# A change to a kernel

A Trainium2 kernel in raw Bass. Each change is traced through the code before it is run; then its result is given, and at the end why.

## The inputs

From the reference program:

~~~python
kernel_name = 'mk_adaln_d1_jaxref_r8_2f5bc7'
~~~

The reference program's inputs, by name, type and shape:

~~~text
L0_attn_x: float32 [16, 256, 128]
L0_attn_W_DQ: float32 [128, 32]
L0_attn_W_UQ: float32 [32, 128]
L0_attn_W_QR: float32 [32, 64]
L0_attn_W_DKV: float32 [128, 32]
L0_attn_W_UK: float32 [32, 128]
L0_attn_W_UV: float32 [32, 128]
L0_attn_W_KR: float32 [128, 4]
L0_attn_W_O: float32 [128, 128]
L0_ffn_norm_weight: float32 [128]
L0_ffn_router_weight: float32 [8, 128]
L0_ffn_gate_up_weight: float32 [8, 704, 128]
L0_ffn_down_weight: float32 [8, 128, 352]
L0_ffn_residual_alpha: float32 []
L0_c: float32 [16, 128]
L0_wmod: float32 [128, 768]
~~~

## The kernel

This version passes the check below. Parts that the changes do not touch are left out, as marked.

~~~python
import math
import numpy as np
import concourse.bass as bass
from concourse import mybir
from contextlib import ExitStack
B, S, D = 16, 256, 128
P = 128
T = S // P
H, DH, DR, DL = 16, 8, 4, 32
DQK = DH + DR
E, HID = 8, 352
HW = 3 * P
NT = B * T
NTOK = B * S
SG = 8
STATS_AFTER = {-1: 1, 0: 2, 1: 3}
LN_EPS, RMS_EPS = 1e-5, 1e-6
SCALE = 1.0 / math.sqrt(DQK)
E_HI = float(np.exp(np.float32(80.0) * np.float32(SCALE)))
E_LO = float(np.exp(np.float32(-80.0) * np.float32(SCALE)))
RG = 4
NQ = H // RG
ROWS = DH + 4 * DR
GROUP = 32
RR = H * DR + 3 * DR
STAGES = (-3, -2, -1, 0, 1, 2, 3)
VW = 32
HALF = 16
QBLK = NTOK // P + 1
QROWS = QBLK * P
DUMMY = E * QBLK
NBLK = (2 * NTOK) // P + E - 1
EARLY = 12
FIRST = 37
assert FIRST <= (EARLY * 2 * S - E * (P - 1)) // P
PAYW = D + 3
PADID = 1 << 20
C_ID, C_UT, C_ONE, C_MASK, C_TRIG = 0, 128, 256, 384, 512
C_IOTA = C_TRIG + 2 * S
C_BASE0 = C_IOTA + E
C_IDS = C_BASE0 + E
C_BLK = C_IDS + 4 * B
C_PAD = C_BLK + 1
CW = C_PAD + PAYW
W_DQ, W_DKV, W_UQR = 0, 128, 256
W_UKV = W_UQR + H * (DH + DR)
W_KR = W_UKV + 2 * H * DH
W_O = W_KR + 3 * DR
W_R = W_O + D
W_NW = W_R + E
W_AL = W_NW + 1
W_CT = W_AL + 1
WW = W_CT + B
F_Q, F_R = 0, 128
F_K = F_R + RR
F_V = F_K + 128
FW = F_V + 128
def adaln_kernel(nc, x, consts, wsmall, wmod, gup, down, out):
    fp32, bf16 = mybir.dt.float32, mybir.dt.bfloat16
    i32, u32 = mybir.dt.int32, mybir.dt.uint32
    ALU, ACT, AX = mybir.AluOpType, mybir.ActivationFunctionType, mybir.AxisListType
    queue = nc.dram_tensor("queue", [(DUMMY + 1) * P, PAYW], fp32).ap()
    ydram = nc.dram_tensor("ydram", [2 * NTOK, D], fp32).ap()
    qdram = nc.dram_tensor("qdram", [2, ROWS, RG, NQ, S], fp32).ap()
    kdram = nc.dram_tensor("kdram", [2, DH, RG, NQ, S], fp32).ap()
    krope = nc.dram_tensor("krope", [2, 4 * DR, NQ, S], fp32).ap()
    modrow = nc.dram_tensor("modrow", [B, 4 * D], fp32).ap()
    ctx = ExitStack()
    with ctx:
        def sb(name, shape, dt=fp32):
            return ctx.enter_context(nc.sbuf_tensor(name, shape, dt))
        def sem(name):
            return ctx.enter_context(nc.semaphore(name))
# ... lines 74 to 77 left out
        gu = sb("gu", [P, E * 2 * HID])
        dn = sb("dn", [P, E * 3 * D])
# ... lines 80 to 138 left out
        SC = ctx.enter_context(nc.psum_tensor("SC", [P, RG, 512], fp32))
        OB, FA, FB, BK = (ctx.enter_context(nc.psum_tensor(n, [P, 512], fp32)) for n in ("OB", "FA", "FB", "BK"))
# ... lines 141 to 154 left out
        DMA = 16
        def need(eng, sm, value):
            if isinstance(value, int) and value <= 0:
                return
            eng.wait_ge(sm, value)
        def apart(eng):
            eng.wait_ge(s["cst_in"], DMA)
        def schedule(emit):
            for i in range(-3, B):
                emit(i, *[0 <= i - behind < B for behind in STAGES])
        def batches(i):
            return [i - behind for behind in STAGES]
        def par(b):
            return b % 2
        def half(b):
            return b // 2
        def xtile(b, t=0, n=T):
            return slice((b * T + t) * D, (b * T + t + n) * D)
        def col(b):
            return slice(b, b + 1)
        NE1 = E - 1
        XBUF = 12
        DEEP = 3
# ... lines 178 to 181 left out
        padi = sb("padi", [1, E], i32)
        wrow = sb("wrow", [P, E])
        ge = sb("ge", [P, E])
        gw = sb("gw", [P, NE1])
        bf_ = sb("bf_", [P, 4])
        bi = sb("bi", [P, 2, 2], i32)
        done = sb("done", [P, E])
        ends = sb("ends", [P, E])
        xb = sb("xb", [P, XBUF, PAYW])
        xTs = sb("xTs", [P, DEEP, P])
        sg = sb("sg", [P, 2, HW])
        hidT = sb("hidT", [P, DEEP, HW])
        wgu = sb("wgu", [P, 2, 2, HW])
        ysb = sb("ysb", [P, XBUF, D])
        gba = stq[:, :, :, :].rearrange("p a j n -> p (a j n)").rearrange("p (b d) -> p b d", d=D)
        NCH = 8
        TCH = NT // NCH
        ybuf = [pt[:, 2 * n:2 * n + 2, :, :].rearrange("p j i c -> p (j i c)") for n in range(2)]
        GUB, XP, YP = (SC[:, 0:2, :], SC[:, 2:4, :]), FA, OB
        SUMS = {1: FA, 3: FB, 5: BK, 7: OB}
        names2 = """table_step table_ready pad_ready padded z_wgu wgu_ready gba_in xt_done xts_ready gu_done
            sg_ready hid_ready y_done y_ready yin0 yin1 yin2 yin3 yin4 yin5 yin6 yin7
            sum0 sum1 sum2 sum3 out_done""".split()
        s.update({n: sem(n) for n in names2})
        xb_in = [sem(f"xb_in{n}") for n in range(XBUF)]
        yscat = [sem(f"yscat{n}") for n in range(XBUF)]
        def slot(b):
            return b % XBUF
        def uses(b):
            return b // XBUF
        REGS = 4
        def listed(b, kind):
            j, part = (b, 0) if b < FIRST else (b - FIRST, 1)
            return bi[j:j + 1, part, kind:kind + 1]
        def expert_registers(eng):
            experts = [eng.alloc_register(f"expert{n}") for n in range(REGS)]
            def load(b):
                if b >= NBLK:
                    return
                if b in (0, FIRST):
                    need(eng, s["table_ready"], 1 + (b == FIRST))
                eng.reg_load([experts[b % REGS]], listed(b, 0))
            def expert(b):
                return nc.snap(experts[b % REGS]).with_bounds(min_val=0, max_val=E - 1)
            return load, expert
        block = ctx.enter_context(nc.Block())
        @block.sync
        def _(sp):
            xv = x.rearrange("b (t p) d -> p (b t) d", p=P)
            xs = xall[:, :].rearrange("p (n d) -> p n d", d=D)
            sp.dma_start(xs[:, 0:8, :], xv[:, 0:8, :]).then_inc(s["x_in0"], DMA)
            sp.dma_start(ws[:, :], wsmall).then_inc(s["ws_in"], DMA)
            sp.dma_start(wm[:, :], wmod).then_inc(s["wm_in"], DMA)
            sp.dma_start(cst[:, :], consts).then_inc(s["cst_in"], DMA)
            for n in range(1, 4):
                sp.dma_start(xs[:, 8 * n:8 * n + 8, :], xv[:, 8 * n:8 * n + 8, :]).then_inc(s["x_in"], DMA)
            sp.dma_start(gu[:, :], gup).then_inc(s["w_in"], DMA)
            sp.wait_ge(s["mrow_ready"], 1)
            sp.dma_start(modrow, mrow[:, :]).then_inc(s["modrow_out"], DMA)
# ... lines 241 to 243 left out
            def load_bc(a):
                apart(sp)
                need(sp, s["h2_ready"], a - 1)
                src = modrow[col(a), 0:3 * D].to_broadcast([P, 3 * D])
                sp.dma_start(bc[:, par(a), :], src).then_inc(bc_in[par(a)], DMA)
            def section(dram, f, first, rows):
                return dram[par(f)][first:first + rows].rearrange("r i j n -> (r i j) n")
            def keys_out(f):
                need(sp, s["cont_ready"], f + 1)
                need(sp, stk_in[par(f)], half(f) * (DMA * 2 * RG))
                sp.dma_start(section(kdram, f, 0, DH), cont[:, par(f), 1, :]).then_inc(s["k_out"], DMA)
                need(sp, s["rope_ready"], f + 1)
                for c in range(2):
                    rows = krope[par(f)][2 * DR * c:2 * DR * (c + 1)]
                    src = rope[H * DR + DR * c:H * DR + DR * c + 2 * DR, par(f), c:c + 1, :]
                    sp.dma_start(rows, src.to_broadcast([2 * DR, NQ, S])).then_inc(s["k_out"], DMA)
            def queries_out(f):
                need(sp, stq_in[par(f)], half(f) * (DMA * RG))
                sp.dma_start(section(qdram, f, 0, DH), cont[:, par(f), 0, :]).then_inc(s["q_out"], DMA)
                for n in range(2):
                    rows = section(qdram, f, DH + 2 * DR * n, 2 * DR).rearrange("(c p) n -> p c n", c=2)
                    sp.dma_start(rows, rope[0:H * DR, par(f), :, :]).then_inc(s["q_out"], DMA)
            def keys_in(v):
                need(sp, s["k_out"], 3 * DMA * (v + 1))
                need(sp, s["sc_done"], NQ * v - NQ)
                for i in range(RG):
                    sp.dma_start(stk[GROUP * i:GROUP * i + DH, par(v), :, :], kdram[par(v)][:, i])\
                      .then_inc(stk_in[par(v)], DMA)
                    sp.dma_start(stk[GROUP * i + DH:GROUP * i + ROWS, par(v), :, :], krope[par(v)])\
                      .then_inc(stk_in[par(v)], DMA)
            def stack(dram, dst, arrived, written, f):
                need(sp, s[written], 3 * DMA * (f + 1))
                need(sp, s["sc_done"], NQ * f - NQ)
                for i in range(RG):
                    sp.dma_start(dst[GROUP * i:GROUP * i + ROWS, par(f), :, :], dram[par(f)][:, i])\
                      .then_inc(arrived[par(f)], DMA)
            def emit(i, pre, front, vproj, attn, back, norm, route):
# ... lines 281 to 290 left out
                if 4 <= i < 8:
                    part = slice((i - 4) * (E // 4) * (3 * D), (i - 3) * (E // 4) * (3 * D))
                    sp.dma_start(dn[:, part], down[:, part]).then_inc(s["w_in"], DMA)
            schedule(emit)
            def load(b):
                _, rows = nc.values_load_multi_w_load_instructions(
                    listed(b, 1), engines=[mybir.EngineType.SP], min_val=0, max_val=DUMMY * P)
                need(sp, yscat[slot(b)], uses(b) * DMA)
                sp.dma_start(xb[:, slot(b), :], queue[bass.ds(rows[0], P), :]).then_inc(xb_in[slot(b)], DMA)
            def pad(e):
                _, rows = nc.values_load_multi_w_load_instructions(
                    padi[0:1, e:e + 1], engines=[mybir.EngineType.SP], min_val=0, max_val=DUMMY * P - P)
                sp.dma_start(queue[bass.ds(rows[0], P), :], cst[:, C_PAD:C_PAD + PAYW]).then_inc(s["padded"], DMA)
            def queues_begun():
                sp.wait_ge(scat[0], EARLY // 2 * 4 * DMA)
                sp.wait_ge(scat[1], EARLY // 2 * 4 * DMA)
            def queues_written():
                sp.wait_ge(scat[0], B // 2 * 4 * DMA)
                sp.wait_ge(scat[1], B // 2 * 4 * DMA)
                sp.wait_ge(s["dummy_out"], DMA)
                sp.wait_ge(s["padded"], E * DMA)
            sp.wait_ge(s["table_ready"], 1)
            queues_begun()
            for b in range(3):
                load(b)
            load_bc(B - 1)
            for b in range(3, 22):
                load(b)
            sp.wait_ge(s["pad_ready"], 1)
            for e in range(E):
                load(22 + e)
# ... lines 322 to 325 left out
            gb_rows = modrow[:, 3 * D:4 * D].rearrange("(o b) d -> o b d", o=1)
            sp.dma_start(gba[:, :, :], gb_rows.to_broadcast([P, B, D])).then_inc(s["gba_in"], DMA)
            sp.wait_ge(s["table_ready"], 2)
            queues_written()
            for b in range(FIRST, NBLK):
                load(b)
            for n in range(XBUF):
                sp.wait_ge(yscat[n], (NBLK - n + XBUF - 1) // XBUF * DMA)
            yv = ydram.rearrange("(k n p) d -> p k n d", p=P, k=2)
            ov = out.rearrange("b (t p) d -> p (b t) d", p=P)
# ... lines 336 to 346 left out
        def _(pe):
# ... lines 348 to 350 left out
            mm(OB[:, 0:B], wm[:, 0:D], scT[:, :], start=True, stop=True)
            mm(OB[:, B:2 * B], wm[:, D:2 * D], scT[:, :], start=True, stop=True).then_inc(s["mod_done"], 1)
            mm(BK[0:B, 0:4 * D], scT[:, :], wm[:, 2 * D:6 * D], start=True, stop=True).then_inc(s["mod_done"], 1)
            pe.wait_ge(s["cst_in"], DMA)
            def fold():
                pe.wait_ge(s["ws_in"], DMA)
                mm(FA[:, 0:F_K - 3 * DR], ws[0:DL, W_DQ:W_DQ + P], ws[0:DL, W_UQR:W_UKV], start=True, stop=True)
                mm(FB[:, 0:2 * H * DH], ws[0:DL, W_DKV:W_DKV + P], ws[0:DL, W_UKV:W_KR], start=True, stop=True)\
                    .then_inc(s["fold_done"], 1)
            fold()
            def scores(a, j):
                if j == 0:
                    need(pe, stq_in[par(a)], (half(a) + 1) * (DMA * RG))
                    need(pe, stk_in[par(a)], (half(a) + 1) * (DMA * 2 * RG))
                need(pe, s["exp_done"], NQ * a + j)
                for kt in range(T):
                    for i in range(RG):
                        at_ = slice(GROUP * i, GROUP * i + ROWS)
                        last = mm(SC[:, i, kt * S:S + kt * P], stk[at_, par(a), j, kt * P:(kt + 1) * P],
                                  stq[at_, par(a), j, kt * P:S], start=True, stop=True)
                last.then_inc(s["sc_done"], 1)
            def modulation_left():
                pe.wait_ge(s["modt_ready"], 1)
                pe.wait_ge(s["mrow_ready"], 1)
                pe.wait_ge(s["bf_ready"], 2)
            def values(a, j):
                need(pe, s["clip_done"], NQ * a + (j + 1))
                if j == 0:
                    need(pe, s["v_ready"], a + 1)
                    need(pe, s["o_ready"], a)
                    if a == 0:
                        modulation_left()
                g, hf = j // 2, j % 2
                for kt in range(T):
                    for i in range(RG):
                        n = hf * (H // 2) + g * RG + i
                        last = mm(OB[VW * i:VW * i + VW, g * S + kt * P:(g + 1) * S],
                                  va[:, par(a), kt, n * VW:(n + 1) * VW], pt[:, j, i, kt * S:S + kt * P],
                                  start=(kt == 0 and hf == 0), stop=(kt == 1 and hf == 1))
                last.then_inc(s["pv_done"], 1)
            def ranks(q):
                need(pe, s["tot_ready"], q + 1)
                R = FB[:, 0:3 * E]
                mm(R[:, 0:E], ut_bf[:, :], tot[:, 0:E], start=True, stop=True)
                mm(R[:, E:2 * E], ut_bf[:, :], tot[:, E:2 * E], start=True, stop=False)
                mm(R[:, E:2 * E], one_bf[:, :], tot[:, 0:E], start=False, stop=True)
                mm(R[:, 2 * E:3 * E], one_bf[:, :], tot[:, 0:E], start=True, stop=False)
                mm(R[:, 2 * E:3 * E], one_bf[:, :], tot[:, E:2 * E], start=False, stop=True)\
                    .then_inc(s["rank_done"], 1)
            def outputs_back(r):
                need(pe, s["o_ready"], r + 1)
                need(pe, s["x2_ready"], r)
                for t in range(T):
                    for n in range(2):
                        last = nc.tensor.transpose(BK[:, (2 * t + n) * P:(2 * t + n + 1) * P],
                                                   ot[:, n, t * P:(t + 1) * P], ident)
                last.then_inc(s["ot_done"], 1)
            def normed_across(u, bank):
                need(pe, s["h2_ready"], u + 1)
                need(pe, s["h2ts_ready"], u)
                for t in range(T):
                    last = nc.tensor.transpose(bank[:, t * P:(t + 1) * P], h2[:, t, :], ident)
                last.then_inc(s["h2t_done"], 1)
            def attended_across(r):
                need(pe, s["norm_done"], r + 1)
                for t in range(T):
                    last = nc.tensor.transpose(BK[:, t * P:(t + 1) * P], at[:, t, :], ident)
                last.then_inc(s["at_done"], 1)
            def logits(u):
                need(pe, s["h2ts_ready"], u + 1)
                for t in range(T):
                    last = mm(FB[:, t * E:(t + 1) * E], h2Ts[:, t * P:(t + 1) * P],
                              ws[:, W_R:W_R + E], start=True, stop=True)
                last.then_inc(s["lg_done"], 1)
            def project(r):
                need(pe, s["ats_ready"], r + 1)
                need(pe, s["wog_ready"], r + 1)
                for t in range(T):
                    last = mm(BK[:, S + t * D:S + (t + 1) * D], aTs[:, t * P:(t + 1) * P], wog[:, :],
                              start=True, stop=True)
                last.then_inc(s["wo_done"], 1)
            def across(b):
                need(pe, xb_in[slot(b)], (uses(b) + 1) * DMA)
                need(pe, s["xts_ready"], b)
                if b == 0:
                    need(pe, s["h2ts_ready"], B - 2)
                nc.tensor.transpose(XP[:, 0:P], xb[:, slot(b), 0:D], ident).then_inc(s["xt_done"], 1)
            def emit(i, pre, front, vproj, attn, back, norm, route):
                g, f, v, a, r, u, q = batches(i)
# ... lines 440 to 495 left out
                if norm:
                    if vproj:
                        need(pe, s["v_ready"], v + 1)
                    else:
                        need(pe, s["bank_free"], q + 1)
                    logits(u)
                if back:
                    project(r)
                if attn:
                    values(a, 1)
            schedule(emit)
            load_expert, expert = expert_registers(pe)
            def gate_up(b):
                need(pe, s["wgu_ready"], b + 1)
                need(pe, s["xts_ready"], b + 1)
                need(pe, s["hid_ready"], b - 1)
                if b == 0:
                    need(pe, s["exp_done"], NQ * B)
                for n in range(2):
                    for c in range(3):
                        last = mm(GUB[b % 2][:, n, c * P:(c + 1) * P], wgu[:, b % 2, n, c * P:(c + 1) * P],
                                  xTs[:, b % DEEP, :], start=True, stop=True)
                last.then_inc(s["gu_done"], 1)
            def down_(b):
                need(pe, s["hid_ready"], b + 1)
                need(pe, s["y_ready"], b)
                if b == 0:
                    need(pe, s["o_ready"], B)
                e = expert(b)
                for n in range(3):
                    last = mm(YP[:, 0:D], hidT[:, b % DEEP, n * P:(n + 1) * P],
                              dn[:, bass.ds(e * (3 * D) + n * D, D)], start=(n == 0), stop=(n == 2))
                last.then_inc(s["y_done"], 1)
            def last_batches(n):
                if n == 0:
                    outputs_back(15)
                if n == 1:
                    need(pe, s["bank_free"], 14)
                    normed_across(14, FB)
                if n == 2:
                    attended_across(15)
                if n == 3:
                    project(15)
                    logits(14)
                if n == 5:
                    ranks(14)
                if n == 8:
                    need(pe, s["bank_free"], 15)
                    normed_across(15, FB)
                if n == 9:
                    logits(15)
                if n == 11:
                    ranks(15)
# ... lines 549 to 574 left out
        def _(act):
            af = nc.scalar.activation
            act.wait_ge(s["ws_in"], DMA)
            af(scT[:, :], ws[:, W_CT:W_CT + B], ACT.Silu).then_inc(s["sil_ready"], 1)
            def exps(a, j):
                need(act, s["sc_done"], NQ * a + (j + 1))
                need(act, s["pv_done"], NQ * a + (j - 3))
                af(pt[:, j, :, 0:S + P], SC[:, :, 0:S + P], ACT.Exp, scale=SCALE).then_inc(s["exp_done"], 1)
            def copy_out(r):
                need(act, s["pv_done"], NQ * r + NQ)
                need(act, s["ot_done"], r)
                af(ot[:, :, :].rearrange("p g n -> p (g n)"), OB[:, :], ACT.Copy).then_inc(s["o_ready"], 1)
            def normalise(g):
                groups = {0: 1, SG // T: 2, SG // T + 2: NT // SG}
                if g in groups:
                    act.wait_ge(s["shift1_ready"], groups[g])
                need(act, s["xT_done"], g)
                for t in range(T):
                    cols = slice(g * T + t, g * T + t + 1)
                    last = af(xn[:, t * D:(t + 1) * D], xall[:, xtile(g, t, 1)], ACT.Identity,
                              scale=rstd1[:, cols], bias=shift1[:, cols])
                last.then_inc(s["xn_ready"], 1)
            def odds(q):
                need(act, s["dif_ready"], q + 1)
                af(ex[:, par(q), :], dif[:, par(q), :], ACT.Exp).then_inc(s["ex_ready"], 1)
            def squares(u):
                need(act, s["h2_ready"], u + 1)
                need(act, s["ve3_ready"], u)
                for t in range(T):
                    need(act, s["ss_ready"], 2 * u + t)
                    af(sqj[:, :], h2[:, t, :], ACT.Square, scale=D ** -0.5, accum_out=ss[:, t:t + 1])\
                        .then_inc(s["ss_ready"], 1)
            def normed_in(u, bank):
                need(act, s["h2t_done"], u + 1)
                need(act, s["lg_done"], u)
                af(h2Ts[:, :], bank[:, 0:S], ACT.Copy).then_inc(s["h2ts_ready"], 1)
            def attended_in(r):
                need(act, s["at_done"], r + 1)
                need(act, s["wo_done"], r)
                af(aTs[:, :], BK[:, 0:S], ACT.Copy).then_inc(s["ats_ready"], 1)
            def queue_rows(u):
                need(act, s["rstd3_ready"], u + 1)
                need(act, scat[par(u)], half(u) * (DMA * 4))
                for t in range(T):
                    last = af(pl[:, par(u), t, :, 0:D], h2[:, t:t + 1, :].to_broadcast([P, 2, D]), ACT.Copy,
                              scale=rstd3[:, t:t + 1])
                last.then_inc(s["pl_ready"], 1)
            load_expert, expert = expert_registers(act)
            def scaled(b):
                need(act, s["gu_done"], b - 1)
                af(wgu[:, b % 2, :, 0:HID],
                   gu[:, bass.ds(expert(b) * (2 * HID), 2 * HID)].rearrange("p (n h) -> p n h", n=2), ACT.Copy,
                   scale=ws[:, W_NW:W_NW + 1]).then_inc(s["wgu_ready"], 1)
            def gates(b):
                need(act, s["gu_done"], b + 1)
                need(act, s["hid_ready"], b - 1)
                af(sg[:, b % 2, :], GUB[b % 2][:, 0, 0:HW], ACT.Silu).then_inc(s["sg_ready"], 1)
            def emit(i, pre, front, vproj, attn, back, norm, route):
                g, f, v, a, r, u, q = batches(i)
                if front:
                    if i == -2:
                        act.wait_ge(s["modt_ready"], 1)
                    need(act, s["xT_done"], f + 1)
                    need(act, s["v_done"], f - 1)
                    af(hT[:, par(f), :], FA[:, 0:S], ACT.Identity, scale=ca1T[:, col(f)], bias=saT[:, col(f)])\
                        .then_inc(s["hT_ready"], 1)
                if attn:
# ... lines 642 to 648 left out
                if front:
                    need(act, s["cont_done"], f + 1)
                    need(act, s["q_out"], 3 * DMA * (f - 1))
                    need(act, s["k_out"], 3 * DMA * (f - 1))
                    af(cont[:, par(f), :, :].rearrange("p c n -> p (c n)"), FA[:, :], ACT.Copy)\
                        .then_inc(s["cont_ready"], 1)
                if route:
# ... lines 656 to 660 left out
                if vproj:
                    if i == -1:
                        act.wait_ge(s["z_va"], 2)
                    need(act, s["v_done"], v + 1)
                    need(act, s["pv_done"], NQ * v - NQ)
                    for hf in range(2):
                        cols = slice(hf * (H // 2) * VW, (hf + 1) * (H // 2) * VW)
                        dst = va[:, par(v), :, cols].rearrange("p t (h w) -> p t h w", w=VW)
                        last = af(dst[:, :, :, hf * HALF:hf * HALF + DH],
                                  FB[:, 0:S].rearrange("p (t f h v) -> p t f h v", t=T, f=2, v=DH)[:, :, hf], ACT.Copy)
                    last.then_inc(s["v_ready"], 1)
                if norm:
                    normed_in(u, FA)
                if a == B - 1:
                    act.wait_ge(s["w_in"], 5 * DMA)
                    act.wait_ge(s["z_wgu"], 1)
                    load_expert(0)
                    load_expert(1)
                    scaled(0)
                if back:
                    attended_in(r)
                if a == B - 1:
                    scaled(1)
                if attn:
                    exps(a, 3)
                if norm:
                    queue_rows(u)
            schedule(emit)
            def last_batches(n):
                if n == 1:
                    squares(14)
                    normed_in(14, FB)
                if n == 2:
                    attended_in(15)
                if n == 3:
                    queue_rows(14)
                if n == 8:
                    squares(15)
                    normed_in(15, FB)
                if n == 13:
                    queue_rows(15)
# ... lines 702 to 713 left out
        def _(dve):
            V = nc.vector
            tt, ts, stt, cp = V.tensor_tensor, V.tensor_scalar, V.scalar_tensor_tensor, V.tensor_copy
            def stats(m):
# ... lines 718 to 725 left out
                tt(dm1[:, :], st[:, :, 1], st[:, :, 4], ALU.subtract)
                tt(va_, st[:, :, 2], st[:, :, 5], ALU.add).then_inc(s["stat_step"], 1)
                need(dve, s["stat_step"], m * 2 + 1)
                ts(me, me, -0.5, None, ALU.mult)
# ... lines 730 to 756 left out
            for src, dst in ((0, 0), (3, 3)):
# ... lines 758 to 765 left out
                stt(out=mrow[:, dst * D:(dst + 1) * D], in0=mabs[:, :], scalar=0.5, in1=msgn[:, :],
                    op0=ALU.max, op1=ALU.mult).then_inc(s["mod_step" if dst == 0 else "mrow_ready"], 1)
                step += 3
            def clip(a, j):
                need(dve, s["exp_done"], NQ * a + (j + 1))
                diag = pt[:, j, :, :].rearrange("p i (n c) -> p (i n) c", c=2 * P)[:, :, 0:P]
                mask = cst[:, C_MASK:C_MASK + P].rearrange("p (o c) -> p o c", o=1).to_broadcast([P, 2 * RG, P])
                stt(out=diag, in0=diag, scalar=E_LO, in1=mask, op0=ALU.max, op1=ALU.min)
                off = pt[:, j, :, P:2 * P]
                ts(off, off, E_LO, E_HI, ALU.max, ALU.min).then_inc(s["clip_done"], 1)
            def residual(u):
                need(dve, s["ve2_ready"], u)
                need(dve, s["wo_done"], u + 1)
                tt(xall[:, xtile(u)], BK[:, S:S + T * D], xall[:, xtile(u)], ALU.add).then_inc(s["x2_ready"], 1)
            def second_stats(u):
                need(dve, s["x2_ready"], u + 1)
                for t in range(T):
                    last = V.bn_stats(st2[:, t, :], xall[:, xtile(u, t, 1)])
                last.then_inc(s["st2_ready"], 1)
                need(dve, s["st2_ready"], u + 1)
                for t in range(T):
                    last = V.bn_aggr(mv2[:, t, :], st2[:, t, :])
                last.then_inc(s["mv2_ready"], 1)
            def centre(u):
                need(dve, s["mv2_ready"], u + 1)
                need(dve, bc_in[par(u)], (half(u) + 1) * DMA)
                for t in range(T):
                    last = stt(out=t1[:, t, :], in0=xall[:, xtile(u, t, 1)], scalar=mv2[:, t, 0:1],
                               in1=bc[:, par(u), D:2 * D], op0=ALU.subtract, op1=ALU.mult)
                last.then_inc(s["t1_ready"], 1)
            def modulate(u):
                need(dve, s["t1_ready"], u + 1)
                need(dve, s["rstd2_ready"], u + 1)
                need(dve, s["pl_ready"], u)
                for t in range(T):
                    last = stt(out=h2[:, t, :], in0=t1[:, t, :], scalar=rstd2[:, t:t + 1],
                               in1=bc[:, par(u), 2 * D:3 * D], op0=ALU.mult, op1=ALU.add)
                last.then_inc(s["h2_ready"], 1)
# ... lines 804 to 823 left out
            def places(q):
                need(dve, s["rank_done"], q + 1)
                rank = FB[:, 0:3 * E]
                tt(pos[:, :, :], rank[:, 0:T * E].rearrange("p (t e) -> p t e", e=E),
                   base[:, :].rearrange("p (o e) -> p o e", o=1).to_broadcast([P, T, E]), ALU.add)\
                    .then_inc(s["pos_ready"], 1)
            def counts(q):
                need(dve, s["pos_ready"], q + 1)
                tt(base[:, :], FB[:, 2 * E:3 * E], base[:, :], ALU.add).then_inc(s["bank_free"], 1)
            def margins(q):
                need(dve, s["ex_ready"], q - 1)
                need(dve, s["rstd3_ready"], q + 1)
                need(dve, s["mx_ready"], q + 1)
                for t in range(T):
                    last = stt(out=dif[:, par(q), t:t + 1], in0=mx[:, t, 1:2], scalar=mx[:, t, 0:1],
                               in1=rstd3[:, t:t + 1], op0=ALU.subtract, op1=ALU.mult)
                last.then_inc(s["dif_ready"], 1)
            def own_places(q):
                need(dve, s["oh_ready"], q + 1)
                tt(pd[:, :, :, :], oh[:, par(q), :, :, :],
                   pos[:, :, :].rearrange("p t (o e) -> p t o e", o=1).to_broadcast([P, T, 2, E]), ALU.mult)\
                    .then_inc(s["pd_ready"], 1)
            heads = BK[:, :].rearrange("p (m w) -> p m w", w=HALF)
            def sums(r):
                need(dve, s["ot_done"], r + 1)
                need(dve, s["at_done"], r)
                V.reciprocal(rden[:, :], heads[:, :, DH]).then_inc(s["rden_ready"], 1)
            def attended(r):
                need(dve, s["rden_ready"], r + 1)
                tt(at[:, :, :].rearrange("p t (m w) -> p (t m) w", w=DH), heads[:, :, 0:DH],
                   rden[:, :].rearrange("p (m o) -> p m o", o=1).to_broadcast([P, T * H, DH]), ALU.mult)\
                    .then_inc(s["norm_done"], 1)
            def shares(q):
                need(dve, s["ex_ready"], q + 1)
                ts(den[:, :], ex[:, par(q), :], 1.0, None, ALU.add).then_inc(s["den_ready"], 1)
# ... lines 859 to 871 left out
            def chain(ins):
                steps[0] += 1
                ins.then_inc(s["table_step"], 1)
                dve.wait_ge(s["table_step"], steps[0])
            J = cst[:, C_BLK:C_BLK + 1]
            def block_ends():
                chain(V.tensor_tensor_scan(bend[:, :], cst[:, C_ONE:C_ONE + E], nbf[:, :], 0.0, ALU.mult, ALU.add))
                chain(ts(wrow[:, :], nbf[:, :], -1.0, float(QBLK), ALU.mult, ALU.add))
            def block_experts():
                chain(ts(ge[:, :], bend[:, :], J, None, ALU.is_le))
                chain(V.tensor_reduce(bf_[:, 0:1], ge[:, 0:NE1], AX.X, ALU.add))
            def block_rows():
                chain(tt(gw[:, :], ge[:, 0:NE1], wrow[:, 0:NE1], ALU.mult))
                chain(V.tensor_reduce(bf_[:, 1:2], gw[:, :], AX.X, ALU.add))
            def first_counts():
                dve.wait_ge(s["bank_free"], EARLY)
                chain(tt(cnti[:, :], base[:, :], cst[:, C_BASE0:C_BASE0 + E], ALU.subtract))
            def first_blocks():
                chain(ts(cnti[:, :], cnti[:, :], P.bit_length() - 1, None, ALU.arith_shift_right))
                chain(cp(nbf[:, :], cnti[:, :]))
            def first_table():
                cp(bi[:, 0, 0:1], bf_[:, 0:1])
                ts(bi[:, 0, 1:2], bf_[:, 1:2], J, float(P), ALU.add, ALU.mult).then_inc(s["table_ready"], 1)
            def first_done():
                chain(ts(ends[:, :], bend[:, :], float(FIRST), None, ALU.min))
                cp(done[:, 0:1], ends[:, 0:1])
                chain(tt(done[:, 1:E], ends[:, 1:E], ends[:, 0:NE1], ALU.subtract))
            def left_counts():
                chain(ts(cnti[:, :], cnt[:, :], float(P - 1), None, ALU.add))
                chain(ts(cnti[:, :], cnti[:, :], P.bit_length() - 1, None, ALU.arith_shift_right))
            def left_blocks():
                chain(cp(nbf[:, :], cnti[:, :]))
                chain(tt(nbf[:, :], nbf[:, :], done[:, :], ALU.subtract))
            def left_weights():
                chain(tt(ends[:, 0:NE1], done[:, 1:E], done[:, 0:NE1], ALU.subtract))
                chain(tt(wrow[:, 0:NE1], wrow[:, 0:NE1], ends[:, 0:NE1], ALU.add))
            def left_rows():
                chain(ts(bf_[:, 1:2], bf_[:, 1:2], done[:, 0:1], J, ALU.add, ALU.add))
                chain(ts(bf_[:, 2:3], bf_[:, 1:2], -1.0, float(DUMMY), ALU.mult, ALU.add))
            def left_table():
                chain(stt(out=bf_[:, 3:4], in0=bf_[:, 2:3], scalar=ge[:, NE1:E], in1=bf_[:, 1:2],
                          op0=ALU.mult, op1=ALU.add))
                cp(bi[:, 1, 0:1], bf_[:, 0:1])
                ts(bi[:, 1, 1:2], bf_[:, 3:4], float(P), None, ALU.mult).then_inc(s["table_ready"], 1)
            def taken(b):
                need(dve, s["xt_done"], b + 1)
                need(dve, s["gu_done"], b - DEEP + 1)
                cp(xTs[:, b % DEEP, :], XP[:, 0:P]).then_inc(s["xts_ready"], 1)
                need(dve, yscat[slot(b)], uses(b) * DMA)
                ts(ysb[:, slot(b), :], xb[:, slot(b), 0:D], xb[:, slot(b), D + 2:D + 3], None, ALU.mult)\
                    .then_inc(s["own_ready"], 1)
            def emit(i, pre, front, vproj, attn, back, norm, route):
                g, f, v, a, r, u, q = batches(i)
                if norm:
                    residual(u)
                if back:
                    clip(r, 3)
                if norm:
                    second_stats(u)
                if route:
# ... lines 932 to 972 left out
                    clip(a, 2)
                if q == EARLY - 1:
                    first_table()
                if norm:
                    choose(u)
                if i in STATS_AFTER:
                    dve.wait_ge(s["x_in"], 3 * DMA)
                    stats(STATS_AFTER[i])
            schedule(emit)
            def hidden(b):
                need(dve, s["sg_ready"], b + 1)
                need(dve, s["y_done"], b - DEEP + 1)
                tt(hidT[:, b % DEEP, :], sg[:, b % 2, :], GUB[b % 2][:, 1, 0:HW], ALU.mult).then_inc(s["hid_ready"], 1)
            def weighted(b):
                need(dve, s["y_done"], b + 1)
                need(dve, s["own_ready"], b + 1)
                stt(out=ysb[:, slot(b), :], in0=YP[:, 0:D], scalar=xb[:, slot(b), D:D + 1],
                    in1=ysb[:, slot(b), :], op0=ALU.mult, op1=ALU.add).then_inc(s["y_ready"], 1)
            def last_batches(n):
                if n == 0:
                    modulate(14)
                if n == 1:
                    sums(15)
                    attended(15)
                if n == 2:
                    shares(13)
                    weights(13)
                if n == 3:
                    residual(15)
                    second_stats(15)
                if n == 4:
                    choose(14)
                if n == 5:
                    places(14)
                    counts(14)
                    centre(15)
                if n == 6:
                    margins(14)
                    own_places(14)
                if n == 7:
                    modulate(15)
                if n == 9:
                    first_done()
                if n == 10:
                    choose(15)
                    shares(14)
                    weights(14)
                if n == 11:
                    places(15)
                    counts(15)
                    dve.wait_ge(s["bank_free"], B)
                    cp(padi[:, :], base[0:1, :]).then_inc(s["pad_ready"], 1)
                    chain(tt(cnt[:, :], base[:, :], cst[:, C_BASE0:C_BASE0 + E], ALU.subtract))
                if n == 12:
                    margins(15)
                    left_counts()
                if n == 13:
                    need(dve, s["dest_ready"], 15)
                    own_places(15)
                    left_blocks()
                if n == 15:
                    block_ends()
                    left_weights()
                if n == 16:
                    block_experts()
                    block_rows()
                if n == 17:
                    left_rows()
                    left_table()
                if n == 18:
                    shares(15)
                    weights(15)
# ... lines 1045 to 1047 left out
            margins(13)
            taken(1)
            second_stats(14)
            places(13)
            counts(13)
            centre(14)
            taken(2)
            own_places(13)
            hidden(0)
            for n in range(NBLK + 1):
                if n + 3 < NBLK:
                    taken(n + 3)
                if n + 1 < NBLK:
                    hidden(n + 1)
                if n >= 1:
                    weighted(n - 1)
                last_batches(n)
            dve.wait_ge(s["gba_in"], DMA)
            dve.wait_ge(s["x2_ready"], B)
            bch = TCH // T
            for n in range(NCH):
                c0, c1 = n * TCH * D, (n + 1) * TCH * D
                if n in SUMS:
                    dve.wait_ge(s["sum0"], n // 2 + 1)
                    both = SUMS[n][:, :]
                else:
                    dve.wait_ge(s[f"yin{n}"], 2 * DMA)
                    tt(ybuf[0][:, c0:c1], ybuf[0][:, c0:c1], ybuf[1][:, c0:c1], ALU.add).then_inc(s["sum1"], 1)
                    dve.wait_ge(s["sum1"], n // 2 + 1)
                    both = ybuf[0][:, c0:c1]
                for m in range(bch):
                    part = slice(m * T * D, (m + 1) * T * D)
                    last = tt(ybuf[1][:, c0:c1][:, part].rearrange("p (t d) -> p t d", d=D),
                              both[:, part].rearrange("p (t d) -> p t d", d=D),
                              gba[:, n * bch + m:n * bch + m + 1, :].to_broadcast([P, T, D]), ALU.mult)
                last.then_inc(s["sum2"], 1)
                dve.wait_ge(s["sum2"], n + 1)
                tt(xall[:, c0:c1], xall[:, c0:c1], ybuf[1][:, c0:c1], ALU.add).then_inc(s["sum3"], 1)
        @block.gpsimd
        def _(pool):
            G = nc.gpsimd
            G.memset(epst[:, 0:T], LN_EPS)
            G.memset(epst[:, T:2 * T], RMS_EPS)
            G.memset(ebase[:, :], math.e)
            G.memset(mhalf[:, :], -0.5).then_inc(s["z_half"], 1)
            pool.wait_ge(s["z_half"], 1)
            def finish_stats(m):
                grp = slice(m * SG, (m + 1) * SG)
                pool.wait_ge(s["mv1_ready"], m + 1)
                G.tensor_tensor(rstd1[:, grp], var1[:, grp], mhalf[:, 0:SG], ALU.pow).then_inc(s["rstd1_ready"], 1)
                pool.wait_ge(s["rstd1_ready"], m + 1)
                G.tensor_tensor(shift1[:, grp], nmean1[:, grp], rstd1[:, grp], ALU.mult)\
                    .then_inc(s["shift1_ready"], 1)
            finish_stats(0)
            pool.wait_ge(s["shift1_ready"], 1)
            G.memset(wgu[:, :, :, HID:HW], 0.0).then_inc(s["z_wgu"], 1)
            G.memset(va[:, :, :, :], 0.0).then_inc(s["z_va"], 1)
            pool.wait_ge(s["z_va"], 1)
            for hf in range(2):
                heads = va[:, :, :, hf * (H // 2) * VW:(hf + 1) * (H // 2) * VW].rearrange("p a t c -> p (a t) c")
                last = G.memset(heads.rearrange("p n (h w) -> p n h w", w=VW)[:, :, :, hf * HALF + DH], 1.0)
            last.then_inc(s["z_va"], 1)
            pool.wait_ge(s["z_va"], 2)
            def second_root(u):
                need(pool, s["mv2_ready"], u + 1)
                G.tensor_tensor(ve2[:, :], mv2[:, :, 1], epst[:, 0:T], ALU.add).then_inc(s["ve2_ready"], 1)
                need(pool, s["ve2_ready"], u + 1)
                need(pool, s["h2_ready"], u)
                G.tensor_tensor(rstd2[:, :], ve2[:, :], mhalf[:, 0:T], ALU.pow).then_inc(s["rstd2_ready"], 1)
            def gated_projection(r):
                need(pool, bc_in[par(r)], (half(r) + 1) * DMA)
                need(pool, s["wo_done"], r)
                G.tensor_tensor(wog[:, :], ws[:, W_O:W_O + D], bc[:, par(r), 0:D], ALU.mult)\
                    .then_inc(s["wog_ready"], 1)
            def result_rows(q):
                need(pool, s["pl_ready"], q + 1)
                ids = cst[:, C_IDS + 2 * T * q:C_IDS + 2 * T * (q + 1)]
                G.tensor_copy(pl[:, par(q), :, :, D + 1].bitcast(i32),
                              ids.bitcast(i32).rearrange("p (t k) -> p t k", k=2)).then_inc(s["id_ready"], 1)
# ... lines 1127 to 1139 left out
            def shares_of(q):
                need(pool, s["w_ready"], q + 1)
                need(pool, s["root3_ready"], q + 1)
                G.tensor_tensor(pl[:, par(q), :, :, D], wts[:, :, :],
                                alpha[:, :].rearrange("p (t k) -> p t k", t=1).to_broadcast([P, T, 2]), ALU.mult)
                own = root3[:, par(q), :].rearrange("p (t k) -> p t k", k=1).to_broadcast([P, T, 2])
                G.tensor_tensor(pl[:, par(q), :, :, D + 2], wts[:, :, :], own, ALU.mult)\
                    .then_inc(s["cols_ready"], 1)
            def send(q, n):
                if n == 0:
                    shares_of(q)
                    need(pool, s["dest_ready"], q + 1)
                    need(pool, s["id_ready"], q + 1)
                    need(pool, s["cols_ready"], q + 1)
                G.indirect_dma_start(queue, bass.IndirectOffsetOnAxis(dest[:, par(q), n:n + 1], 0),
                                     pl[:, par(q), n // 2, n % 2, :], None).then_inc(scat[par(q)], DMA)
# ... lines 1156 to 1178 left out
            def results_out(b):
                need(pool, s["y_ready"], b + 1)
                pool.reg_add(bound, below, 1)
                G.indirect_dma_start(ydram, bass.IndirectOffsetOnAxis(xb[:, slot(b), D + 1:D + 2].bitcast(u32), 0),
                                     ysb[:, slot(b), :], None, bounds_check=bound, oob_is_err=False)\
                 .then_inc(yscat[slot(b)], DMA)
            def odds(q):
                need(pool, s["dif_ready"], q + 1)
                G.tensor_tensor(ex[:, par(q), :], ebase[:, :], dif[:, par(q), :], ALU.pow).then_inc(s["ex_ready"], 1)
            def roots(n):
                if n == 2:
                    third_root(14)
                if n == 4:
                    second_root(15)
                if n == 9:
                    third_root(15)
            def last_batches(n):
                if n == 3:
                    send(13, 0)
                if n == 5:
                    send(13, 1)
                if n == 7:
                    send(13, 2)
                if n == 8:
                    odds(14)
                    result_rows(14)
                if n == 10:
                    send(13, 3)
                if n in (12, 14, 16, 18):
                    send(14, (n - 12) // 2)
                if n == 13:
                    odds(15)
                if n == 15:
                    result_rows(15)
                if n in (20, 22, 24, 26):
                    send(15, (n - 20) // 2)
# ... lines 1215 to 1224 left out
def host_constants():
# ... lines 1226 to 1239 left out
    for t in range(T):
        for k in range(2):
            for b in range(B):
                c[:, C_IDS + 2 * (T * b + t) + k] = (k * NTOK + b * S + t * P + p).astype(np.int32).view(np.float32)
    c[:, C_BLK] = p
    c[:, C_PAD + D + 1] = np.full(P, PADID, np.int32).view(np.float32)
    return c
def host_layout(a):
    w = np.zeros((P, WW), np.float32)
    def grouped(m, rows):
        return m.reshape(DL, NQ, RG, rows).transpose(0, 3, 2, 1).reshape(DL, H * rows)
    w[0:DL, W_DQ:W_DQ + D] = a["L0_attn_W_DQ"].T
    w[0:DL, W_DKV:W_DKV + D] = a["L0_attn_W_DKV"].T
    w[0:DL, W_UQR:W_UQR + H * DH] = grouped(a["L0_attn_W_UQ"], DH)
    w[0:DL, W_UQR + H * DH:W_UKV] = grouped(a["L0_attn_W_QR"], DR)
    w[0:DL, W_UKV:W_UKV + H * DH] = grouped(a["L0_attn_W_UK"], DH)
    uv = a["L0_attn_W_UV"].reshape(DL, 2, 2, RG, DH)
    w[0:DL, W_UKV + H * DH:W_KR] = uv.transpose(0, 2, 1, 3, 4).reshape(DL, H * DH)
    w[:, W_KR:W_KR + 3 * DR] = a["L0_attn_W_KR"][:, [0, 1, 2, 3, 1, 0, 3, 2, 0, 1, 2, 3]]
    w[:, W_O:W_O + D] = a["L0_attn_W_O"].reshape(2, 2, RG, DH, D).transpose(0, 2, 1, 3, 4).reshape(H * DH, D)
    w[:, W_R:W_R + E] = a["L0_ffn_router_weight"].T
    w[:, W_NW] = a["L0_ffn_norm_weight"]
    w[:, W_AL] = a["L0_ffn_residual_alpha"]
    w[:, W_CT:W_CT + B] = a["L0_c"].T
    gup = np.ascontiguousarray(a["L0_ffn_gate_up_weight"].transpose(2, 0, 1).reshape(P, E * 2 * HID))
    dn = np.zeros((E, 3 * P, D), np.float32)
    dn[:, 0:HID, :] = a["L0_ffn_down_weight"].transpose(0, 2, 1)
    dn = np.ascontiguousarray(dn.reshape(E, 3, P, D).transpose(2, 0, 1, 3).reshape(P, E * 3 * D))
    return w, gup, dn
def kernel(**inputs):
    import concourse.bacc as bacc
    from concourse.bass_utils import run_bass_kernel_spmd
    a = {k: np.asarray(v) for k, v in inputs.items()}
    w, gup, dn = host_layout(a)
    arrays = {"x": np.ascontiguousarray(a["L0_attn_x"]), "consts": host_constants(), "wsmall": w,
              "wmod": np.ascontiguousarray(a["L0_wmod"]), "gup": gup, "down": dn}
    nc = bacc.Bacc("TRN2", target_bir_lowering=False, num_devices=1)
    args = [nc.dram_tensor(n, v.shape, mybir.dt.float32, kind="ExternalInput").ap() for n, v in arrays.items()]
    out = nc.dram_tensor("out", (B, S, D), mybir.dt.float32, kind="ExternalOutput").ap()
    adaln_kernel(nc, *args, out)
    r = run_bass_kernel_spmd(nc, [arrays], core_ids=[0])
    return r.results[0]["out"]
~~~

## The check

Each version is built for the chip and then run in the instruction-level simulator with its race detector on. The run must end, and the outputs must be finite and agree with the reference within bounds. A version can fail by a data race, a semaphore race, a deadlock, NaN or inf, wrong values, a read of memory that it has not written, or a refusal by the build. The simulator fills memory that was never written with NaN and refuses most reads of bytes that still belong to an earlier tile.

## Change 1, to the kernel above

~~~diff
--- before.py
+++ after.py
@@ -191,7 +191,7 @@
         xTs = sb("xTs", [P, DEEP, P])
         sg = sb("sg", [P, 2, HW])
         hidT = sb("hidT", [P, DEEP, HW])
-        wgu = sb("wgu", [P, 2, 2, HW])
+        wgu = sb("wgu", [P, 2, 2 * HID])
         ysb = sb("ysb", [P, XBUF, D])
         gba = stq[:, :, :, :].rearrange("p a j n -> p (a j n)").rearrange("p (b d) -> p b d", d=D)
         NCH = 8
@@ -199,7 +199,7 @@
         ybuf = [pt[:, 2 * n:2 * n + 2, :, :].rearrange("p j i c -> p (j i c)") for n in range(2)]
         GUB, XP, YP = (SC[:, 0:2, :], SC[:, 2:4, :]), FA, OB
         SUMS = {1: FA, 3: FB, 5: BK, 7: OB}
-        names2 = """table_step table_ready pad_ready padded z_wgu wgu_ready gba_in xt_done xts_ready gu_done
+        names2 = """half_done table_step table_ready pad_ready padded z_hid wgu_ready gba_in xt_done xts_ready gu_done
             sg_ready hid_ready y_done y_ready yin0 yin1 yin2 yin3 yin4 yin5 yin6 yin7
             sum0 sum1 sum2 sum3 out_done""".split()
         s.update({n: sem(n) for n in names2})
@@ -224,6 +224,8 @@
             def expert(b):
                 return nc.snap(experts[b % REGS]).with_bounds(min_val=0, max_val=E - 1)
             return load, expert
+        def side(b):
+            return slice(P // 2 * (b % 2), P // 2 * (b % 2 + 1))
         block = ctx.enter_context(nc.Block())
         @block.sync
         def _(sp):
@@ -505,16 +507,23 @@
                     values(a, 1)
             schedule(emit)
             load_expert, expert = expert_registers(pe)
+            def last_half(b):
+                return mm(GUB[b % 2][side(b), 1, 2 * P:HW], wgu[:, b % 2, 5 * P:2 * HID], xTs[:, b % DEEP, :],
+                          start=True, stop=True)
             def gate_up(b):
                 need(pe, s["wgu_ready"], b + 1)
                 need(pe, s["xts_ready"], b + 1)
                 need(pe, s["hid_ready"], b - 1)
                 if b == 0:
                     need(pe, s["exp_done"], NQ * B)
-                for n in range(2):
-                    for c in range(3):
-                        last = mm(GUB[b % 2][:, n, c * P:(c + 1) * P], wgu[:, b % 2, n, c * P:(c + 1) * P],
-                                  xTs[:, b % DEEP, :], start=True, stop=True)
+                if b % 2:
+                    last_half(b - 1)
+                    last_half(b).then_inc(s["half_done"], 1)
+                elif b == NBLK - 1:
+                    last_half(b).then_inc(s["half_done"], 1)
+                for c in range(5):
+                    last = mm(GUB[b % 2][:, c // 3, c % 3 * P:(c % 3 + 1) * P], wgu[:, b % 2, c * P:(c + 1) * P],
+                              xTs[:, b % DEEP, :], start=True, stop=True)
                 last.then_inc(s["gu_done"], 1)
             def down_(b):
                 need(pe, s["hid_ready"], b + 1)
@@ -622,8 +631,9 @@
             load_expert, expert = expert_registers(act)
             def scaled(b):
                 need(act, s["gu_done"], b - 1)
-                af(wgu[:, b % 2, :, 0:HID],
-                   gu[:, bass.ds(expert(b) * (2 * HID), 2 * HID)].rearrange("p (n h) -> p n h", n=2), ACT.Copy,
+                if b % 2 == 0:
+                    need(act, s["half_done"], b // 2)
+                af(wgu[:, b % 2, :], gu[:, bass.ds(expert(b) * (2 * HID), 2 * HID)], ACT.Copy,
                    scale=ws[:, W_NW:W_NW + 1]).then_inc(s["wgu_ready"], 1)
             def gates(b):
                 need(act, s["gu_done"], b + 1)
@@ -673,7 +683,6 @@
                     normed_in(u, FA)
                 if a == B - 1:
                     act.wait_ge(s["w_in"], 5 * DMA)
-                    act.wait_ge(s["z_wgu"], 1)
                     load_expert(0)
                     load_expert(1)
                     scaled(0)
@@ -916,6 +925,8 @@
             def taken(b):
                 need(dve, s["xt_done"], b + 1)
                 need(dve, s["gu_done"], b - DEEP + 1)
+                if b >= DEEP:
+                    need(dve, s["half_done"], (b - DEEP) // 2 + 1)
                 cp(xTs[:, b % DEEP, :], XP[:, 0:P]).then_inc(s["xts_ready"], 1)
                 need(dve, yscat[slot(b)], uses(b) * DMA)
                 ts(ysb[:, slot(b), :], xb[:, slot(b), 0:D], xb[:, slot(b), D + 2:D + 3], None, ALU.mult)\
@@ -982,7 +993,16 @@
             def hidden(b):
                 need(dve, s["sg_ready"], b + 1)
                 need(dve, s["y_done"], b - DEEP + 1)
-                tt(hidT[:, b % DEEP, :], sg[:, b % 2, :], GUB[b % 2][:, 1, 0:HW], ALU.mult).then_inc(s["hid_ready"], 1)
+                if b == 0:
+                    need(dve, s["z_hid"], 1)
+                tt(hidT[:, b % DEEP, 0:2 * P], sg[:, b % 2, 0:2 * P], GUB[b % 2][:, 1, 0:2 * P], ALU.mult)
+                tt(hidT[64:96, b % DEEP, 2 * P:HW], sg[64:96, b % 2, 2 * P:HW], GUB[b % 2][96:P, 0, 2 * P:HW], ALU.mult)
+                if b % 2:
+                    hidden_half(b)
+            def hidden_half(b):
+                need(dve, s["half_done"], b // 2 + 1)
+                tt(hidT[0:64, b % DEEP, 2 * P:HW], sg[0:64, b % 2, 2 * P:HW], GUB[b % 2][side(b), 1, 2 * P:HW],
+                   ALU.mult).then_inc(s["hid_ready"], 1)
             def weighted(b):
                 need(dve, s["y_done"], b + 1)
                 need(dve, s["own_ready"], b + 1)
@@ -1057,10 +1077,14 @@
             for n in range(NBLK + 1):
                 if n + 3 < NBLK:
                     taken(n + 3)
+                if n == 0:
+                    hidden_half(0)
                 if n + 1 < NBLK:
                     hidden(n + 1)
                 if n >= 1:
                     weighted(n - 1)
+                if n % 2 and n + 1 < NBLK:
+                    hidden_half(n + 1)
                 last_batches(n)
             dve.wait_ge(s["gba_in"], DMA)
             dve.wait_ge(s["x2_ready"], B)
@@ -1100,7 +1124,7 @@
                     .then_inc(s["shift1_ready"], 1)
             finish_stats(0)
             pool.wait_ge(s["shift1_ready"], 1)
-            G.memset(wgu[:, :, :, HID:HW], 0.0).then_inc(s["z_wgu"], 1)
+            G.memset(hidT[:, :, 2 * P:HW], 0.0).then_inc(s["z_hid"], 1)
             G.memset(va[:, :, :, :], 0.0).then_inc(s["z_va"], 1)
             pool.wait_ge(s["z_va"], 1)
             for hf in range(2):
@@ -1261,9 +1285,11 @@
     w[:, W_NW] = a["L0_ffn_norm_weight"]
     w[:, W_AL] = a["L0_ffn_residual_alpha"]
     w[:, W_CT:W_CT + B] = a["L0_c"].T
-    gup = np.ascontiguousarray(a["L0_ffn_gate_up_weight"].transpose(2, 0, 1).reshape(P, E * 2 * HID))
+    unit = np.concatenate([np.arange(0, 256), np.arange(288, HID), np.arange(256, 288)])
+    both = np.concatenate([unit, HID + np.arange(256, 288), HID + np.arange(0, 256), HID + np.arange(288, HID)])
+    gup = np.ascontiguousarray(a["L0_ffn_gate_up_weight"][:, both].transpose(2, 0, 1).reshape(P, E * 2 * HID))
     dn = np.zeros((E, 3 * P, D), np.float32)
-    dn[:, 0:HID, :] = a["L0_ffn_down_weight"].transpose(0, 2, 1)
+    dn[:, 0:HID, :] = a["L0_ffn_down_weight"].transpose(0, 2, 1)[:, unit]
     dn = np.ascontiguousarray(dn.reshape(E, 3, P, D).transpose(2, 0, 1, 3).reshape(P, E * 3 * D))
     return w, gup, dn
 def kernel(**inputs):
~~~

### Trace

1. The hunks, in order.
 - `wgu` goes from [P,2,2,384] to [P,2,704].
 - `z_wgu` is replaced by `z_hid`, and `half_done` is new.
 - `side(b)` gives partitions 0:64 for even b and 64:128 for odd b.
 - PE: `last_half` writes the second bank of `GUB[b % 2]`, columns 256:384. `gate_up` does five full chunks, and last halves are issued in pairs.
 - ACT: `scaled` copies 704 contiguous columns, with a `half_done` wait for even b. The `z_wgu` wait goes.
 - DVE: `taken` gets a `half_done` wait. `hidden` splits into two `tt` plus `hidden_half`, and the loop places the even halves.
 - Pool: the memset moves from `wgu` padding to `hidT[:, :, 256:384]`.
 - Host: gate/up columns and down rows are permuted.

2. Columns. 2·HID = 704 = 5·128 + 64. `unit` is 0..255, 288..351, 256..287 (352 entries). `both` appends up 256..287, up 0..255 and up 288..351 (32+256+64 = 352). Chunk 2 (256..383) therefore holds gate 288..351 on partitions 0..63, gate 256..287 on 64..95 and up 256..287 on 96..127. Chunks 3 and 4 hold up 0..255, and 640..703 hold up 288..351.

3. Products. `hidT[64:96]` = silu(gate 256..287) from `sg[64:96]` times `GUB[96:P, 0, 2P:HW]`, up 256..287: matched. `hidT[0:64]` = silu(gate 288..351) times `GUB[side(b), 1, 2P:HW]`, up 288..351: matched. Down rows use `[:, unit]`, so positions 256..319 are units 288..351 and 320..351 are units 256..287, and rows 352..383 stay zero. The values agree.

4. Are `hidT[96:128]` bytes written before `down_` reads them? Pool zeroes all three slots. `hidden(0)` waits `z_hid` before its first `tt`, and PE waits `hid_ready`, which follows that. DVE writes only rows 0:96 of the third chunk. No NaN can meet the zero down rows. The old `wgu` padding is no longer read, so dropping its wait is sound.

5. Operand legality. `last_half` has K=128, M=64, N=128. Its output starts at partition 0 or 64, both column tile starts, inside one bank. The two halves of a pair go to SC banks 1 and 3. `tt` has one PSUM input; its SBUF input and output start together at 64 or 0, while the PSUM input starts at 96, 0 or 64. The Trainium skill's quadrant warning (VectorE page) concerns two SBUF inputs, so that hang does not apply. `start=True` clears bits, not data, so later chunks in the bank leave the last half intact.

6. WAR on `wgu`. For b=2, `last_half(0)` sits in `gate_up(1)`, and `scaled(2)` waits `half_done` 1. For b=3, `last_half(1)` precedes the `gu_done` increment of `gate_up(1)`, and `scaled(3)` waits `gu_done` 2. For b=70 the wait is 35, the pair (68,69). All closed.

7. WAR on `xTs`. `taken(3)` waits `half_done` 1 (batch 0), `taken(4)` waits 1 (batch 1), `taken(5)` waits 2 (batch 2) and `taken(70)` waits 34 (batch 67). Closed. `hidT` slots still wait `y_done` b-2, and `sg` waits `hid_ready` b-1, now raised by the final product.

8. Last trip. NBLK = 64+7 = 71, so b=70 is even and unpaired. `elif b == NBLK - 1` makes `half_done` 36. At n=69, `hidden_half(70)` waits 36. At n=70 there is no half call. `hid_ready` reaches 71, with no double increment: 0 before the loop body's `hidden(1)`, 2 at n=1, and so on.

9. Does the extra dependence close a cycle? The PE loop is left out, but the old DVE order (`hidden(n+1)` before `weighted(n-1)`) forces `gate_up(n+1)` before `down_(n)`; otherwise the passing code would stop. At n=1 DVE does `taken(4)`, `hidden(2)`, `weighted(0)`, `hidden_half(2)`. The last needs `gate_up(3)`, which needs `xts_ready` 4 (done), `hid_ready` 2 (done) and `wgu_ready` 4 from `scaled(3)`. `down_(1)` needs `y_ready` 1 from `weighted(0)`, already issued. At n=0 `taken(3)` needs `gate_up(1)`: `xts_ready` 2, `hid_ready` 0, both met.

10. The tail batches: can DVE stop in `hidden_half(n+1)` before `last_batches(n)` while PE needs that work? PE n=2 needs `norm_done` from DVE n=1, PE n=5 needs work of n=4, PE n=8 needs `modulate(15)` of n=7 and PE n=11 needs n=10. With `gate_up(n+1)` ahead of `last_batches(n)` on PE, no cycle appears. That placement is in left-out lines, so some risk remains.

11. Bank conflicts. `gates(b)` and the second `tt` both read GUB bank 0, but `sg_ready` orders them. For even b, can `hidden(b)` read bank 1 columns 0:256 while `last_half(b)` writes columns 256:384 of it? The Trainium skill's PSUM page counts same bank and quadrant as a collision even at disjoint columns. For b=2, if `down_(1)` precedes `gate_up(3)`, its `y_ready` 1 comes from `weighted(0)`, issued after `hidden(2)` on VectorE, whose queue is strict FIFO. That would order the read before the write.

12. For b=0 no `down_` precedes. `gate_up(1)` waits only `wgu_ready` 2, `xts_ready` 2 and `hid_ready` 0, none after `hidden(0)`. The other direction could come through ACT: if `scaled(2)` is issued before `gates(0)`, `half_done` 1 precedes `sg_ready` 1. Those ACT lines are left out. Otherwise the pair is ordered only by time: `last_half(0)` leads `gate_up(1)`, and `hidden(0)` must first wait for the whole of `gates(0)`. The bytes are disjoint, so values hold either way. This stays a possible conflict, not a certain one.

13. Weighing. Values, counts, reuse waits and the odd last block all close. The riskiest new access is the `last_half(0)` write into SC bank 1 beside `hidden(0)`'s read. Its bytes are disjoint, `hidden_half(0)` waits `half_done` 1, and later even blocks are likely covered by `y_ready`. The forecast is a pass, with the bank conflict as the main alternative and a cycle through the unseen PE order behind it.

Verdict before the run: it passes the check (chance of passing: 66 in 100).

### Result

The version failed with a data race.

~~~text
PsumBankConflict: PSUM bank conflict (core 0): DVE READ(SC) and the earlier PE WRITE(SC) both use PSUM bank 1, partitions 0-31, and nothing orders them: the earlier instruction is PE instruction #1396 and engine DVE is only synchronized with PE instructions through #1387.
Prior Instruction I-3691 :  PE Matmult wait:S[xts_ready]>=2 out=[dt.float32@SC_set+768:[[2048, 64], [1, 128]]] in=[dt.float32@xTs_set:[[384, 128], [1, 128]], dt.float32@wgu_set+640:[[1408, 128], [1, 64]]] start_tensor_calc=True stop_tensor_calc=True tile_size=(128, 64) tile_position=(0, 0) 
Current Instruction I-9350 : DVE TensorTensor wait:S[z_hid]>=1 out=[dt.float32@hidT_set:[[1152, 128], [1, 256]]] in=[dt.float32@sg_set:[[768, 128], [1, 256]], dt.float32@SC_set+512:[[2048, 128], [1, 256]]] op=AluOpType.mult 
~~~

## Trying a fix

Step 12 found it: PE #1396 is `last_half(0)` inside `gate_up(1)`, DVE's I-9350 is `hidden(0)`, both on PSUM bank 1, partitions 0-31. Placing each pair's halves in the odd batch's bank, already guarded by `hid_ready`, needs no new PE wait; `hidden_half` then awaits `gu_done`.

~~~diff
--- before.py
+++ after.py
@@ -225,4 +225,6 @@
                 return nc.snap(experts[b % REGS]).with_bounds(min_val=0, max_val=E - 1)
             return load, expert
+        def pair(b):
+            return min(b | 1, NBLK - 1)
         def side(b):
             return slice(P // 2 * (b % 2), P // 2 * (b % 2 + 1))
@@ -509,5 +511,5 @@
             load_expert, expert = expert_registers(pe)
             def last_half(b):
-                return mm(GUB[b % 2][side(b), 1, 2 * P:HW], wgu[:, b % 2, 5 * P:2 * HID], xTs[:, b % DEEP, :],
+                return mm(GUB[pair(b) % 2][side(b), 1, 2 * P:HW], wgu[:, b % 2, 5 * P:2 * HID], xTs[:, b % DEEP, :],
                           start=True, stop=True)
             def gate_up(b):
@@ -1001,6 +1003,6 @@
                     hidden_half(b)
             def hidden_half(b):
-                need(dve, s["half_done"], b // 2 + 1)
-                tt(hidT[0:64, b % DEEP, 2 * P:HW], sg[0:64, b % 2, 2 * P:HW], GUB[b % 2][side(b), 1, 2 * P:HW],
+                need(dve, s["gu_done"], pair(b) + 1)
+                tt(hidT[0:64, b % DEEP, 2 * P:HW], sg[0:64, b % 2, 2 * P:HW], GUB[pair(b) % 2][side(b), 1, 2 * P:HW],
                    ALU.mult).then_inc(s["hid_ready"], 1)
             def weighted(b):
~~~

`gate_up(1)` now writes only banks 2 and 3 while `hidden(0)` reads 0 and 1. The `hid_ready` wait frees bank 3 before each pair after the first, for which `gate_up(0)` has waited `exp_done`, and `gu_done` keeps `hidden_half` behind the chunks that follow in that bank. Batch 70 keeps its own bank, since `pair(70)` is 70. No PE wait is added; a cycle in the left-out loop order or another fault after the first stop remains the main risk. A pass is favoured. Chance of passing: 82 in 100.

The patched version passed the check.

The run confirms that the bank conflict is gone and that no other fault shows, though the patched version was not run on a chip. The patch cures the fault: both halves stay paired on separate column tiles. It gives up an overlap: for an even batch other than 70, `hidden_half` now waits for all five chunks of the next `gate_up`, not only for the pair. For batch 70 it waits for the chunks of its own `gate_up`. The runs tested the bank move and the `gu_done` wait only together.

## Why change 1 failed

The deciding rule comes from the message and the Trainium skill's PSUM page: two engines must not touch one bank and 32-partition quadrant together, even at disjoint columns. Before the change, the next write to batch 0's second bank came in `gate_up(2)`, behind `hid_ready` 1. The change puts the write of `last_half(0)` to that bank in `gate_up(1)`, whose waits do not follow `hidden(0)`. On a chip an overlap raises `PSUM_COLLISION` and can corrupt the read; not run.

The trace in hindsight. Step 12 reached the exact pair and found no wait, then said "The bytes are disjoint, so values hold either way" and called it "a possible conflict, not a certain one". Both were wrong. The PSUM page, used in step 11, says colliding readers mostly get wrong data even on disjoint columns. The check also asks for an ordering: "ordered only by time" is already the fault. The escape through `scaled(2)` before `gates(0)` was supposed, not shown, and the message rules it out. Step 13 then let the matching values outweigh the missing edge.

Step 8 holds: read as batches, its "0 before" and "2 at n=1" name where `hidden_half(0)` and `hidden_half(2)` stand, and the total is 71. Step 11's argument for b=2 is sound given `down_(1)` before `gate_up(3)`, but it does not reach b=0.

To carry over. When a matmul is postponed into a later batch's group but still writes the earlier batch's PSUM bank, look for an ordering between it and every other engine's read or write of that bank and quadrant, starting with the first batch. A semaphore wait gives it, directly or through a chain of waits and queue order. Disjoint columns do not excuse a missing ordering.
